# A change to a kernel

A Trainium2 kernel in raw Bass. Each change is traced through the code before it is run; then its result is given, and at the end why.

## The inputs

The reference program's inputs, by name, type and shape:

~~~text
x: float32 [8, 112, 256]
ctx_1024: float32 [8, 375, 256]
g_xattn: float32 [2]
g_ffn: float32 [2]
L0_xattn_Wq: float32 [256, 256]
L0_xattn_Wkv: float32 [256, 512]
L0_xattn_Wp: float32 [256, 256]
L0_xattn_bp: float32 [256]
L0_xattn_ln_g: float32 [16]
L0_xattn_ln_b: float32 [16]
L0_ffn_weight: float32 [256, 256]
L0_ffn_aux_weight1: float32 [256, 256]
L0_ffn_aux_weight2: float32 [256, 256]
L0_ffn_bias: float32 [256]
L1_xattn_Wq1: float32 [256, 512]
L1_xattn_Wk1: float32 [256, 512]
L1_xattn_Wv1: float32 [256, 512]
L1_xattn_Wk2: float32 [256, 512]
L1_xattn_Wv2: float32 [256, 512]
L1_xattn_Wo: float32 [512, 256]
L1_xattn_bo: float32 [256]
L1_ffn_gate_w: float32 [8, 256]
L1_ffn_gate_up_proj: float32 [8, 2048, 256]
L1_ffn_down_proj: float32 [8, 256, 1024]
~~~

## The kernel

This version passes the check below. Parts that the changes do not touch are left out, as marked.

~~~python
import numpy as np
import concourse.bass as bass
from concourse import mybir
from contextlib import ExitStack
F = mybir.dt.float32
FR = mybir.dt.float32r
I32 = mybir.dt.int32
U32 = mybir.dt.uint32
ALU = mybir.AluOpType
ACT = mybir.ActivationFunctionType
AX = mybir.AxisListType
NB, NQ, NC, D = 8, 112, 375, 256
H0, H1 = 16, 8
NT = NB * NQ
NE, NI = 8, 1024
KT1 = [(0, 112), (112, 125), (237, 125), (362, 125)]
KT0 = [(0, 125), (125, 125), (250, 125)]
EPS = 1e-5
class Queue:
    def __init__(self, sem):
        self.sem, self.n, self.items, self.guard = sem, 0, [], []
    def put(self, make, *waits):
        self.n += 1
        self.items.append((make, flat(waits), (self.sem, 1)))
        return (self.sem, self.n)
    def dma(self, count, make, *waits):
        count.n += 16
        self.items.append((make, flat(waits), (count.sem, 16)))
        return (count.sem, count.n)
    def control(self, make):
        self.items.append((make, None, None))
    def issue(self, eng):
        seen = [{}]
        for make, waits, inc in self.items:
            if waits is None:
                make(eng, seen)
                continue
            for sem, value in waits:
                if seen[-1].get(sem.name, 0) < value:
                    eng.wait_ge(sem, value)
                    seen[-1][sem.name] = value
            make(eng).then_inc(*inc)
def f_(ap):
    return ap.bitcast(F)
def matmul3(e, out, a, b, start, stop):
    (ah, al), (bh, bl) = a, b
    e.matmul(out, ah, bh, start=start, stop=False)
    e.matmul(out, ah, bl, start=False, stop=False)
    return e.matmul(out, al, bh, start=False, stop=stop)
class Count:
    def __init__(self, sem):
        self.sem, self.n = sem, 0
def flat(x):
    if x is None:
        return []
    if isinstance(x, list) or (isinstance(x, tuple) and not (len(x) == 2 and isinstance(x[1], int))):
        return [t for y in x for t in flat(y)]
    return [x]
class Ring:
    def __init__(self, slots):
        self.slots, self.idle, self.free = list(slots), list(range(len(slots))), [[] for _ in slots]
    def take(self):
        k = self.idle.pop(0)
        return self.slots[k], self.free[k], k
    def release(self, k, *tokens):
        self.free[k] = flat(tokens)
        self.idle.append(k)
def build(nc, A, out):
    ctx = ExitStack()
    with ctx:
        def sb(name, shape, dt=F):
            return ctx.enter_context(nc.sbuf_tensor(name, shape, dt))
        def sem(name):
            return ctx.enter_context(nc.semaphore(name))
        def overlay(size, *groups):
            made = {}
            for group in groups:
                with ExitStack() as own:
                    for name, n, dt in group:
                        made[name] = own.enter_context(nc.sbuf_tensor(name, [128, n], dt))
            sb(groups[0][0][0] + "_all", [128, size])
            return made
        pe, act, dve, pool, sp = (Queue(sem(n)) for n in ("s_pe", "s_act", "s_dve", "s_pool", "s_sp"))
        ps = ctx.enter_context(nc.psum_tensor("ps", [128, 8, 512], F))
        ident = sb("ident", [128, 128])
        X = sb("X", [NQ, NB, D])
        XN = sb("XN", [NQ, NB, D])
        st = sb("st", [NQ, NB, 6])
        mv = sb("mv", [NQ, NB, 2])
        ve = sb("ve", [NQ, NB])
        rstd = sb("rstd", [NQ, NB])
        mhalf = sb("mhalf", [128, 48])
        gt = sb("gt", [128, 4])
        tg = sb("tg", [128, 4])
        w1n = ("Wq1", "Wk1", "Wv1", "Wk2", "Wv2")
        B = overlay(30720,
# ... lines 97 to 104 left out
        def tile(name, *shape):
            a = B[name][0:shape[0], :]
            if len(shape) == 3:
                a = a.rearrange("p (a b) -> p a b", a=shape[1])
            if len(shape) == 4:
                a = a.rearrange("p (a b c) -> p a b c", a=shape[1], b=shape[2])
            return a
        CT, ZT = tile("CT", 128, 2, 3000), tile("ZT", 128, 1024)
        QM = [tile(f"QM{i}", 128, H0, NQ) for i in range(2)]
# ... lines 114 to 116 left out
        KK = [tile(f"KK{i}", 128, 8, 488) for i in range(2)]
        QL = [tile(f"QL{i}", 128, 2, 8, NQ) for i in range(2)]
        VV = [tile(f"VV{i}", 125, 4, 512) for i in range(2)]
        W1 = {n: tile(n, 128, 2, 512) for n in w1n}
        WO = tile("WO", 128, 4, 256)
        WR, WL = [B[f"WR{i}"] for i in range(3)], [B[f"WL{i}"] for i in range(3)]
        WH = [B[f"WH{i}"] for i in range(2)]
        WS, XGf = overlay(3584, [("WS", 3584, F)], [("XGf", 2048, FR)]).values()
        XTf, XTo = overlay(1792, [("XT", 1792, F)], [("XTo", 1536, FR)]).values()
        XT = XTf[:, :].rearrange("p (a b) -> p a b", a=2)
        def cols(o, a, b):
            return WS[:, o:o + a * b].rearrange("p (a b) -> p a b", a=a)
        Wq0, Wkv, Wp = cols(0, 2, 256), cols(512, 2, 512), cols(1536, 2, 256)
        FW = [cols(2048 + 512 * i, 2, 256) for i in range(3)]
        GW = sb("GW", [128, 2, NE])
# ... lines 132 to 134 left out
        PF = sb("P", [128, 1536])
        P = PF[0:NQ, :].rearrange("p (a b) -> p a b", a=3)
        PT = sb("PT", [128, 8, 448])
# ... lines 138 to 147 left out
        def load(q, make, *waits):
            nsem[0] += 1
            return q.dma(Count(sem(f"s_in{nsem[0]}")), make, *waits)
        l_x = load(sp, lambda e: e.dma_start(X[:, :, :], A["x"].rearrange("b p d -> p b d")))
        l_wq = load(sp, lambda e: e.dma_start(Wq0[:, :, :], A["L0_xattn_Wq"].rearrange("(k p) n -> p k n", p=128)))
# ... lines 153 to 170 left out
        xs = nc.dram_tensor("xs", [NE * NT, D], F).ap()
        ys = nc.dram_tensor("ys", [NE * NT, D], F).ap()
        c_z = dve.put(lambda e: e.memset(ZT, 0.0))
        n_z = Count(sem("s_zero"))
        zeroed = []
        def zero_fill(*waits):
            for dst in (xs, ys):
                dz = dst.rearrange("(p r) d -> p (r d)", p=128)
                for i in range(14):
                    t = sp.dma(n_z, lambda e, i=i, dz=dz: e.dma_start(dz[:, i * 1024:(i + 1) * 1024], ZT), c_z, waits)
            zeroed.append(t)
        c_id0 = pool.put(lambda e: e.memset(ident[:, :], 0.0))
        c_id = pool.put(lambda e: e.affine_select(out=ident[:, :], in_=ident[:, :], compare_op=ALU.not_equal,
                                                  fill=1.0, base=0, pattern=[[-1, 128]], channel_multiplier=1), c_id0)
        c_mh = pool.put(lambda e: e.memset(mhalf[:, :], -0.5))
        c = pool.put(lambda e: e.iota(mi[:, 0:1], pattern=[[0, 1]], base=0, channel_multiplier=1))
        c = dve.put(lambda e: e.tensor_scalar(mi[:, 1:2], mi[:, 0:1], 16, None, ALU.bitwise_and), c)
        c = dve.put(lambda e: e.tensor_copy(mk[:, 0:1], mi[:, 1:2]), c)
# ... lines 189 to 192 left out
        for i in range(2):
            c = pool.put(lambda e, i=i: e.memset(V0[i], 0.0))
            v0h = V0[i].rearrange("p b (h d) -> p (b h) d", d=32)
            c_v1.append(pool.put(lambda e, v0h=v0h: e.memset(v0h[:, :, 16:17], 1.0), c))
            c_kp.append(dve.put(lambda e, i=i: e.tensor_copy(K0[i][:, :, 375:376], ZT[:, 0:8].unsqueeze(2)), c_z))
        c_tg = act.put(lambda e: e.activation(tg[:, :], gt[:, :], ACT.Tanh), l_gx, l_gf)
        c_g4 = dve.put(lambda e: e.tensor_scalar(G4, G, 4.0, None, ALU.mult), l_gb)
        c_b4 = dve.put(lambda e: e.tensor_scalar(B4, Bt, 4.0, None, ALU.mult), l_gb2)
        def center(W, load_tok):
            toks = []
            for k in range(2):
                w = W[:, k, 0:256].rearrange("p (h d) -> p h d", d=16)
                s, u = S2[:, 0:16], S2[:, 16:32]
                a = dve.put(lambda e, w=w, s=s: e.tensor_reduce(s, w, AX.X, ALU.add), load_tok, toks)
                b = dve.put(lambda e, s=s, u=u: e.tensor_scalar(u, s, 1.0 / 16, None, ALU.mult), a, toks)
                c = dve.put(lambda e, w=w, u=u: e.tensor_tensor(
                    w, w, u.unsqueeze(2).to_broadcast([128, 16, 16]), ALU.subtract), b)
                toks = [c]
            return toks
# ... lines 212 to 216 left out
        def later(fn):
            pending.append(fn)
        def run_pending():
            now, pending[:] = pending[:], []
            for fn in now:
                fn()
        def norm_stats(b, *waits):
            a = dve.put(lambda e: e.bn_stats(st[:, b, :], X[:, b, :]), waits)
            a = dve.put(lambda e: e.bn_aggr(mv[:, b, :], st[:, b, :]), a, waits)
            a = pool.put(lambda e: e.tensor_scalar(ve[:, b:b + 1], mv[:, b, 1:2], EPS, None, ALU.add), a)
            rsw[b] = pool.put(lambda e: e.tensor_tensor(rstd[:, b:b + 1], ve[:, b:b + 1], mhalf[0:NQ, 0:1], ALU.pow),
                              a, c_mh)
        def norm_apply(b):
            xnw[b] = dve.put(lambda e: e.tensor_scalar(XN[:, b, :], X[:, b, :], mv[:, b, 0:1], rstd[:, b:b + 1],
                                                       ALU.subtract, ALU.mult), rsw[b], xnr.get(b))
# ... lines 232 to 238 left out
            def copied():
                c = act.put(lambda e: e.activation(XT[:, :, b * NQ:(b + 1) * NQ],
                                                   ps[:, bk, 0:2 * NQ].rearrange("p (k n) -> p k n", k=2), ACT.Copy),
                            t, xtr.get(b))
                misc.release(r, c)
                xtw[b] = c
# ... lines 245 to 248 left out
        def head_norm(get, n, g, be_, store):
            st_ = {}
            def products():
# ... lines 252 to 254 left out
                def squares():
# ... lines 256 to 258 left out
                    def stats():
                        b = dve.put(lambda e: e.tensor_reduce(
                            ss[0:n, i, :], sq[0:n, i, :].rearrange("p (h d) -> p h d", d=16), AX.X, ALU.add), a, fr)
                        d = pool.put(lambda e: e.tensor_scalar(sv[0:n, i, :], ss[0:n, i, :], 1.0 / 16, EPS,
                                                               ALU.mult, ALU.add), b, fr)
                        d = pool.put(lambda e: e.tensor_tensor(sr[0:n, i, :], sv[0:n, i, :], mhalf[0:n, 0:16],
                                                               ALU.pow), d, c_mh)
                        st_["sq"] = (i, ri, k, rk, b, c, d)
                    later(stats)
                later(squares)
            def scaled():
                i, ri, k, rk, b, c, d = st_["sq"]
                v = kn[0:n, k, :].rearrange("p (h d) -> p h d", d=16)
                a = dve.put(lambda e: e.tensor_tensor(
                    v, v, sr[0:n, i, :].unsqueeze(2).to_broadcast([n, 16, 16]), ALU.mult), c, d)
                sqq.release(ri, a, b)
                a = pool.put(lambda e: e.tensor_tensor(kn[0:n, k, :], kn[0:n, k, :], g[0:n, :], ALU.mult),
                             a, l_gb, c_g4)
                a = pool.put(lambda e: e.tensor_tensor(kn[0:n, k, :], kn[0:n, k, :], be_[0:n, :], ALU.add),
                             a, l_gb2, c_b4)
                st_["kn"] = (k, rk, a)
            def parts():
# ... lines 281 to 283 left out
                if g is G:
                    o = KHL[0:n, s, :, :].rearrange("p g (r v d) -> p g r v d", r=2, v=2)
                    hi, lo = o[:, :, :, 0, :], o[:, :, :, 1, :]
                else:
                    o = KHL[0:n, s, :, :].rearrange("p g (v r d) -> p g v r d", r=2, v=2)
                    hi, lo = o[:, :, 0, :, :], o[:, :, 1, :, :]
                a = act.put(lambda e: e.activation(hi.bitcast(FR), x, ACT.Copy), a, hfr)
                def low():
                    c = dve.put(lambda e: e.tensor_tensor(lo, x, hi, ALU.subtract), a, hfr)
                    knq.release(rk, a, c)
                    store([a, c], s, rs)
# ... lines 295 to 297 left out
        def at(step, fn):
            events.setdefault(step, []).append(fn)
        def kv_plan(b):
            buf = b % 2
            qk[b], vv[b] = [], []
            lct = l_ct[0 if b < 1 else 1]
            hl = {}
            def key_products(j):
                off = b * NC + j * 125
                bk, fr, r = misc.take()
                for k in range(2):
                    t = pe.put(lambda e, k=k: e.matmul(ps[0:125, bk, 0:256], CT[:, k, off:off + 125],
                                                       Wkv[:, k, 0:256], start=(k == 0), stop=(k == 1)),
                               lct, w_kv, fr)
                return bk, r, t
            def query_products():
                bk, fr, r = misc.take()
                for k in range(2):
                    t = pe.put(lambda e, k=k: e.matmul(ps[0:NQ, bk, 0:256], XT[:, k, b * NQ:(b + 1) * NQ],
                                                       Wq0[:, k, :], start=(k == 0), stop=(k == 1)),
                               xtw[b], w_q, fr)
                xtr[b] = t
                return bk, r, t
            def values(j):
# ... lines 322 to 327 left out
                def copied():
                    v = act.put(lambda e: e.activation(
                        V0[buf][:, j, :].rearrange("p (h d) -> p h d", d=32)[:, :, 0:16],
                        ps[0:125, bk, 0:256].rearrange("p (h d) -> p h d", d=16), ACT.Copy),
                        t, c_v1, vfree[b - 2] if b > 1 else None)
                    misc.release(r, v)
                    vv[b].append(v)
                later(copied)
            def spread(j, c):
                tok, s, rs = hl[j]
                m = NQ if j is None else 125
                bk, fr, r = misc.take()
                for g in range(4):
# ... lines 341 to 346 left out
                def copied():
# ... lines 348 to 351 left out
                        def second():
                            w.append(dve.put(lambda e: e.tensor_scalar(
                                qv[:, 4 * c:4 * c + 4, 1, :], src, mk[:, 1:2], None, ALU.mult), t, c_mk, w, free_))
                            misc.release(r, w)
                            qk[b].extend(w)
# ... lines 357 to 359 left out
                    if c == 0:
                        w = act.put(lambda e: e.activation(o, src, ACT.Copy), t, free_)
                    else:
                        w = dve.put(lambda e: e.tensor_copy(o, src), t, free_)
                    misc.release(r, w)
# ... lines 365 to 367 left out
            for j, when in ((0, -8), (1, -4), (None, 0), (2, 4)):
                get = query_products if j is None else (lambda j=j: key_products(j))
                n, g, be_ = (NQ, G4, B4) if j is None else (125, G, Bt)
                steps = head_norm(get, n, g, be_, lambda tok, s, rs, j=j: hl.update({j: (tok, s, rs)}))
                for fn, d in zip(steps, (0, 5, 7)):
# ... lines 373 to 378 left out
            for j, when in enumerate((5, 8, 13)):
                at(base + when, lambda j=j: values(j))
        def kv1_gen(b, over):
            n, buf = NB + b, b % 2
            kf = [sfree[n - 2], over]
            qk[n], vv[n] = [], []
            xb = XT[:, :, b * NQ:(b + 1) * NQ]
            if b < 2:
                qk[n].append(dve.put(lambda e: e.tensor_copy(KK[buf][:, :, 487:488], mhalf[:, 0:8].unsqueeze(2)),
                                     kf, c_mh))
            for f in range(4):
# ... lines 390 to 398 left out
                def copied(f=f, bk=bk, r=r, t=t):
                    half_ = [(slice(64 * i, 64 * i + 64), slice(64 - 64 * i, 128 - 64 * i)) for i in range(2)]
                    a = [act.put(lambda e, i=i, hi=hi: e.activation(
                        KK[buf][hi, 2 * f + i, 0:487], ps[hi, bk, 0:487], ACT.Copy), t, kf)
                        for i, (hi, lo) in enumerate(half_)]
                    c = [dve.put(lambda e, i=i, hi=hi, lo=lo: e.tensor_tensor(
                        KK[buf][lo, 2 * f + i, 0:487], ps[hi, bk, 0:487], f_(KK[buf][hi, 2 * f + i, 0:487]),
                        ALU.subtract), a[i], kf) for i, (hi, lo) in enumerate(half_)]
                    qk[n].extend(a + c)
                    misc.release(r, c)
# ... lines 409 to 411 left out
            for f in range(4):
                for k in range(2):
                    t = pe.put(lambda e, k=k, f=f, bk=bk: e.matmul(
                        ps[:, bk, f * NQ:(f + 1) * NQ], W1["Wq1"][:, k, f * 128:(f + 1) * 128], xb[:, k, :],
                        start=(k == 0), stop=(k == 1)), fr, l_w1["Wq1"], xtw[b])
            qf = [kf, vfree[n - 2]] if b == 0 else kf
            def q_copied(bk=bk, r=r, t=t):
                for i in range(2):
# ... lines 420 to 432 left out
            yield
            vf = [vfree[n - 2], over, zeroed]
            for j in range(4):
                bk, fr, r = misc.take()
                rows = NQ if j == 0 else 125
                for k in range(2):
                    if j == 0:
# ... lines 440 to 442 left out
                        xtr[b] = t
                    else:
                        off = b * NC + (j - 1) * 125
                        t = pe.put(lambda e, k=k, bk=bk, off=off: e.matmul(
                            ps[0:125, bk, :], CT[:, k, off:off + 125], W1["Wv2"][:, k, :],
                            start=(k == 0), stop=(k == 1)), fr, l_w1["Wv2"], l_ct)
                def v_copied(j=j, bk=bk, r=r, t=t, rows=rows):
                    c = act.put(lambda e: e.activation(VV[buf][0:rows, j, :], ps[0:rows, bk, :], ACT.Copy), t, vf)
                    misc.release(r, c)
                    vv[n].append(c)
                later(v_copied)
                yield
        SR, TR = Ring([0, 1]), Ring([2, 3])
        PR, PTR = Ring([0, 1, 2]), Ring(range(8))
        MR = Ring([0, 1, 2])
# ... lines 458 to 460 left out
        HA = S2[:, 2048:2496].rearrange("p (i c n) -> p i c n", i=2, c=2)
        HB = S2[:, 2496:2944].rearrange("p (i c n) -> p i c n", i=2, c=2)
        def shape_of(n):
            return (0, n, H0, KT0, 4, NC) if n < NB else (1, n - NB, H1, KT1, 2, NQ + NC)
        def stage_s(n, h):
            layer, b, heads, kts, group, nk = shape_of(n)
            buf = b % 2
            bk, fr, r = SR.take()
            if layer == 0:
                t = pe.put(lambda e: e.matmul(ps[0:NQ, bk, 0:376], QM[buf][:, h, :], K0[buf][:, h // 2, :],
                                              start=True, stop=True), fr, qk[n], c_kp)
            else:
                for v in range(2):
                    t = pe.put(lambda e, v=v: e.matmul(ps[0:NQ, bk, 0:488], QL[buf][:, v, h, :], KK[buf][:, h, :],
# ... lines 475 to 481 left out
            if layer == 0:
                a = act.put(lambda e: e.activation(P[:, p, 0:nk], ps[0:NQ, bk, 0:nk], ACT.Exp,
                                                   bias=nm[:, m:m + 1]), a, pfr)
            else:
                a = act.put(lambda e: e.activation(P[:, p, 0:nk], ps[0:NQ, bk, 0:nk], ACT.Exp,
                                                   bias=nm[:, m:m + 1], accum_out=rsum[:, buf, h:h + 1]),
# ... lines 488 to 491 left out
        def stage_t(n, h):
# ... lines 493 to 501 left out
            if h % 2 == 0 or (layer == 0 and h % 4 != 1):
                c = act.put(lambda e: e.activation(PT[0:125, s, 0:w], ps[0:125, bk, 0:w], ACT.Copy), t, pfr)
            else:
                c = dve.put(lambda e: e.tensor_copy(PT[0:125, s, 0:w], ps[0:125, bk, 0:w]), t, pfr)
            TR.release(r, c)
            info[("t", n, h)] = (c, s, sr_)
        def stage_v(n, h0):
            layer, b, heads, kts, group, nk = shape_of(n)
            buf = b % 2
            if layer == 0:
                for j, (o, w) in enumerate(kts):
                    for i in range(group):
                        h = h0 + i
                        c, s, sr_ = info[("t", n, h)]
                        t = pe.put(lambda e, j=j, i=i, s=s, h=h: e.matmul(
                            ps[32 * i:32 * i + 32, 4, (h // 4) * NQ:(h // 4) * NQ + NQ],
                            V0[buf][:, j, h * 32:h * 32 + 32], PT[0:125, s, j * NQ:(j + 1) * NQ],
                            start=(j == 0), stop=(j == 2), tile_position=(0, 32 * i)), c, obfree[0], vv[n])
            else:
                for i in range(group):
                    h = h0 + i
# ... lines 523 to 534 left out
        def residual(b, bk, bi, gi, t, r, tanh=False):
# ... lines 536 to 539 left out
            def added(a=a):
                a = dve.put(lambda e: e.scalar_tensor_tensor(X[:, b, :], tt[:, i, :], tg[0:NQ, gi:gi + 1],
                                                             X[:, b, :], ALU.mult, ALU.add), a, c_tg, xnw[b])
                ttf[i] = a
                norm_stats(b, a)
            def tanhed():
                c = act.put(lambda e: e.activation(tt[:, i, :], tt[:, i, :], ACT.Tanh), a)
                later(lambda: added(c))
            if tanh:
                later(tanhed)
            else:
                added()
        def tail_gen(n, t):
            layer, b, heads, kts, group, nk = shape_of(n)
            yield
            if layer == 0:
# ... lines 556 to 570 left out
                misc.release(r, a)
            else:
                a = dve.put(lambda e: e.reciprocal(rd[:, 0:8], rsum[:, b % 2, :]), info[("p", n, 7)][0], awt[0])
                a = dve.put(lambda e: e.tensor_tensor(
# ... lines 575 to 580 left out
            yield
            nt = 2 if layer == 0 else 4
            bk2, fr, r = misc.take()
            for i in range(nt):
# ... lines 585 to 591 left out
            bk3, fr, r = misc.take()
            W, lw, bi, gi = (Wp, l_wp, 0, 0) if layer == 0 else (WO, l_wo, 2, 1)
            for i in range(nt):
                t = pe.put(lambda e, i=i: e.matmul(ps[0:NQ, bk3, 0:256], aT[:, i * NQ:(i + 1) * NQ], W[:, i, :],
# ... lines 596 to 599 left out
            yield
            for _ in range(2 if layer == 0 else 0):
                yield
            norm_apply(b)
# ... lines 604 to 613 left out
            for stage, dst, free_ in ((0, HA[:, i], haf), (1, HB[:, i], hbf)):
# ... lines 615 to 624 left out
                if stage == 0:
                    xtr[b] = t
                else:
                    haf[i] = t
                cur, src = c, dst
# ... lines 630 to 639 left out
            yield
            for _ in range(2 if layer == 0 else 0):
                yield
            norm_apply(b)
            yield
            transposed(b)
        R = {n: sb("r_" + n, [NQ, NB, NE]) for n in ("p", "e1", "o1", "e2", "o2", "p2", "m", "t", "u")}
        r1 = {n: sb("q_" + n, [NQ, NB]) for n in ("mx", "z", "v1", "v2", "a", "b", "w1", "w2", "s1", "s2", "d")}
        i1, i2 = sb("i1", [NQ, NB], U32), sb("i2", [NQ, NB], U32)
        cnt = sb("cnt", [NQ, NE], I32)
        dec = sb("dec", [NQ, NE])
        ebase = sb("ebase", [NQ, NE])
        base_ = sb("base", [NQ, 2, NE])
        ebi = sb("ebi", [NQ, 2, NE], I32)
        tri, ones = sq[0:NQ, 0, 0:NQ], sq[0:NQ, 1, 0:NQ]
        n_sc = Count(sem("s_scatter"))
        con, base_tok, scattered, w_toks = {}, [None], [None], []
        V = lambda f, *w: dve.put(f, *w)
        def router_constants():
            c1 = pool.put(lambda e: e.iota(ebi[:, 0, :], pattern=[[NT, NE]], base=0, channel_multiplier=0))
            c2 = pool.put(lambda e: e.iota(ebi[:, 1, :], pattern=[[-1, NE]], base=NE, channel_multiplier=0))
            c1 = pool.put(lambda e: e.tensor_copy(ebase[:, :], ebi[:, 0, :]), c1)
            con["dec"] = pool.put(lambda e: e.tensor_copy(dec[:, :], ebi[:, 1, :]), c2)
            base_tok[0] = pool.put(lambda e: e.tensor_copy(base_[:, 0, :], ebase[:, :]), c1)
            con["ones"] = c3 = pool.put(lambda e: e.memset(ones[:, :], 1.0), qk[NB - 1])
            con["tri"] = pool.put(lambda e: e.affine_select(out=tri[:, :], in_=ones[:, :], compare_op=ALU.is_ge,
                                                            fill=0.0, base=-1, pattern=[[1, NQ]],
                                                            channel_multiplier=-1), c3)
        def route(b):
            r = {n: R[n][:, b, :] for n in R}
            q = {n: r1[n][:, b:b + 1] for n in r1}
            bk, fr, rr = misc.take()
            for k in range(2):
                t = pe.put(lambda e, k=k: e.matmul(ps[0:NQ, bk, 0:8], XT[:, k, b * NQ:(b + 1) * NQ], GW[:, k, :],
                                                   start=(k == 0), stop=(k == 1)), xtw[b], l_gw, fr)
            yield
            a = V(lambda e: e.tensor_reduce(q["mx"], ps[0:NQ, bk, 0:8], AX.X, ALU.max), t)
            a = V(lambda e: e.tensor_scalar(r["t"], ps[0:NQ, bk, 0:8], q["mx"], None, ALU.subtract), a)
            misc.release(rr, a)
            a = act.put(lambda e: e.activation(r["u"], r["t"], ACT.Exp), a)
            yield
            a = V(lambda e: e.tensor_reduce(q["z"], r["u"], AX.X, ALU.add), a)
            a = V(lambda e: e.reciprocal(q["d"], q["z"]), a)
            a = V(lambda e: e.tensor_scalar(r["p"], r["u"], q["d"], None, ALU.mult), a)
            def first_of(src, v, eq, mx, oh, a):
                a = V(lambda e: e.tensor_reduce(v, src, AX.X, ALU.max), a)
                a = V(lambda e: e.scalar_tensor_tensor(eq, src, v, dec[:, :], ALU.is_equal, ALU.mult), a, con["dec"])
                a = V(lambda e: e.tensor_reduce(mx, eq, AX.X, ALU.max), a)
                return V(lambda e: e.tensor_scalar(oh, eq, mx, None, ALU.is_equal), a)
            a = first_of(r["p"], q["v1"], r["e1"], q["a"], r["o1"], a)
            a = V(lambda e: e.scalar_tensor_tensor(r["p2"], r["o1"], -2.0, r["p"], ALU.mult, ALU.add), a)
            yield
            a = first_of(r["p2"], q["v2"], r["e2"], q["b"], r["o2"], a)
            m_tok = V(lambda e: e.tensor_tensor(r["m"], r["o1"], r["o2"], ALU.add), a)
            yield
            bk2, fr, rr2 = misc.take()
            pe.put(lambda e: e.matmul(ps[0:NQ, bk2, 0:8], tri[:, :], r["m"], start=True, stop=True),
                   m_tok, con["tri"], fr)
            t = pe.put(lambda e: e.matmul(ps[0:NQ, bk2, 8:16], ones[:, :], r["m"], start=True, stop=True),
                       con["ones"])
            a = V(lambda e: e.tensor_tensor(q["s1"], q["v1"], q["v2"], ALU.add), m_tok)
            a = V(lambda e: e.reciprocal(q["s2"], q["s1"]), a)
            V(lambda e: e.tensor_tensor(q["w1"], q["v1"], q["s2"], ALU.mult), a)
            w_toks.append(V(lambda e: e.tensor_tensor(q["w2"], q["v2"], q["s2"], ALU.mult), a))
            yield
            i, j = b % 2, 1 - b % 2
            a = V(lambda e: e.tensor_tensor(r["u"], ps[0:NQ, bk2, 0:8], base_[:, i, :], ALU.add), t, base_tok[0])
            c = V(lambda e: e.tensor_tensor(base_[:, j, :], ps[0:NQ, bk2, 8:16], base_[:, i, :], ALU.add),
                  t, base_tok[0], a)
            misc.release(rr2, c)
            base_tok[0] = c
            slots = []
            for oh, s_, i_ in ((r["o1"], q["a"], i1), (r["o2"], q["b"], i2)):
                a = V(lambda e, oh=oh: e.tensor_tensor(r["t"], r["u"], oh, ALU.mult), a)
                a = V(lambda e, s_=s_: e.tensor_reduce(s_, r["t"], AX.X, ALU.add), a)
                a = V(lambda e, s_=s_, i_=i_: e.tensor_copy(i_[:, b:b + 1], s_), a)
                slots.append(a)
            for i_, tok in zip((i1, i2), slots):
                scattered[0] = pool.dma(n_sc, lambda e, i_=i_: e.indirect_dma_start(
                    xs, bass.IndirectOffsetOnAxis(ap=i_[:, b:b + 1], axis=0), XN[:, b, :], None),
                    tok, xnw[b], zeroed)
        lag_t, lag_v = 2, 4
        items = [(n, h) for n in range(2 * NB) for h in range(shape_of(n)[2])]
        first = {n: items.index((n, 0)) for n in range(2 * NB)}
        for b in range(NB):
            kv_plan(b)
        at(first[1] + 1, lambda: zero_fill(qk[1]))
        for b in range(NB):
            g, base = [None], first[NB + b - 1]
            def begin(b=b, g=g):
                g[0] = kv1_gen(b, qk[NB - 1] if b < 2 else [])
            def more(g=g):
                next(g[0], None)
            whens = (0, 2, 4, 5, 7, 9, 10, 12, 14) if b == 0 else (0, 1, 2, 3, 4, 4, 5, 6, 7)
            at(base + whens[0], begin)
            for w in whens:
                at(base + w, more)
        at(first[NB] + 1, router_constants)
        pre_free = []
        at(first[2 * NB - 1], lambda: pre_free.append((pe.sem, pe.n)))
        tails = []
        for s in range(min(events), len(items) + lag_v + 1):
            run_pending()
            if 0 <= s < len(items):
                stage_s(*items[s])
            if 0 <= s - lag_t < len(items):
                stage_t(*items[s - lag_t])
            if 0 <= s - lag_v < len(items):
                n2, h2 = items[s - lag_v]
                group = shape_of(n2)[4]
                if h2 % group == group - 1:
                    g = stage_v(n2, h2 - group + 1)
                    if g is not None:
                        next(g)
                        tails.append(g)
            for g in list(tails):
                if next(g, 0) == 0:
                    tails.remove(g)
            for fn in events.get(s, ()):
                fn()
        big_free = [vfree[2 * NB - 1]]
        wfree_ = {i: pre_free if i < 5 else big_free for i in range(6)}
        while tails or pending:
            run_pending()
            for g in list(tails):
                if next(g, 0) == 0:
                    tails.remove(g)
        big_free = [(pe.sem, pe.n)]
        wfree_[5] = big_free
        xt3 = list(xtw.values())
        ln3 = list(xnw.values())
        w_sem = [Count(sem(f"s_wg{i}")) for i in range(9)]
        wraw, wl = {}, {}
        wread = {}
        def load_expert(e_):
            i = e_ % 3
            for c, (o, n, src) in enumerate(((0, 2048, A["gupT"][e_, :, 0:2048]), (2048, 2048, A["gupT"][e_, :, 2048:4096]),
                                             (4096, 2048, A["dwnT"][e_]))):
                wraw[(e_, c)] = sp.dma(w_sem[3 * i + c], lambda e, o=o, n=n, src=src: e.dma_start(WR[i][:, o:o + n], src),
                                       wfree_[min(3 * e_ + c, 5)] if e_ < 2 else big_free, wread.get(e_ - 3))
        def split_piece(e_, c, first_=False):
            cs = slice(c * 1024, (c + 1) * 1024)
            w, l, h = WR[e_ % 3][:, cs], WL[e_ % 3][:, cs], WH[e_ % 2][:, cs]
            a = act.put(lambda e: e.activation(h, w, ACT.Copy), wraw[(e_, c // 2)], wread.get(e_ - 2))
            q = pool if c % 2 and not first_ else dve
            b = q.put(lambda e: e.tensor_tensor(l, w, f_(h), ALU.subtract), a)
            wl.setdefault(e_, {})[c] = b
        load_expert(0)
        load_expert(1)
        load_expert(2)
        n_tok = V(lambda e: e.tensor_tensor(cnt[:, :], base_[:, 0, :], ebase[:, :], ALU.subtract), base_tok[0])
        sct = scattered[0]
        n_xg = [Count(sem(f"s_xg{i}")) for i in range(5)]
        n_y = [Count(sem(f"s_y{i}")) for i in range(4)]
        begun = [(dve.sem, dve.n), (act.sem, act.n)]
        PTf = PT[:, :, :].rearrange("p a b -> p (a b)")
        HS = PTf[:, 0:1024]
        SG, H32 = (PTf[:, o:o + 1024].rearrange("p (a b) -> p a b", a=2) for o in (1024, 2048))
        HT = HTf[:, 0:3072].rearrange("p (j v n) -> p j v n", j=3, v=2)
        HTo = (HTf[:, 3072:4096], XTo[:, 0:1024])
        XGT = XGf[:, :].rearrange("p (j v n) -> p j v n", j=2, v=2)
        XGTo = XTo[:, 1024:1536].rearrange("p (v n) -> p v n", v=2)
        YS = cols(2048, 4, 256)
        XG = PF[:, 0:1280].rearrange("p (a b) -> p a b", a=5)
        pairs, slots_h = Ring([(0, 1), (2, 3), (4, 7)]), Ring([0, 1, 2])
        halves = Ring([0, 1])
        ybank = [list(begun), list(begun)]
        for ring in (pairs, slots_h, halves):
            ring.free = [list(begun) for _ in ring.free]
        xgfree, xtf, ysf, tl, unit = {}, {}, {}, {}, {}
        def tile_load(row, xi):
            return sp.dma(n_xg[xi], lambda e: e.dma_start(XG[:, xi, :], xs[row:row + 128, :]),
                          sct, xgfree.get(xi), big_free)
        def load_pair(e_):
            tl[e_] = [tile_load(e_ * NT + t_ * 128, 2 * (e_ % 2) + t_) for t_ in range(2)]
        def x_in(e_):
            j = e_ % 2
            (bk, _), fr, r = pairs.take()
            for t_ in range(2):
                for k in range(2):
                    t = pe.put(lambda e, k=k, t_=t_: e.transpose(
                        ps[:, bk, k * 256 + t_ * 128:k * 256 + t_ * 128 + 128],
                        XG[:, 2 * j + t_, k * 128:(k + 1) * 128], ident[:, :]), tl[e_], fr)
                xgfree[2 * j + t_] = t
            a = act.put(lambda e: e.activation(XGT[:, j, 0, :], ps[:, bk, :], ACT.Copy), t, xtf.get(j), begun)
            c = dve.put(lambda e: e.tensor_tensor(XGT[:, j, 1, :], ps[:, bk, :], f_(XGT[:, j, 0, :]), ALU.subtract),
                        a, xtf.get(j))
            pairs.release(r, c)
            tl[("x", e_)] = [a, c]
        def up(e_, dc):
            j = e_ % 2
            banks, fr, r = pairs.take()
            for part_ in range(2):
                for c2 in range(2):
                    for k in range(2):
                        o = k * 2048 + part_ * 1024 + (2 * dc + c2) * 128
                        t = pe.put(lambda e, k=k, o=o, part_=part_, c2=c2: matmul3(
                            e, ps[:, banks[part_], c2 * 256:(c2 + 1) * 256],
                            [WH[e_ % 2][:, o:o + 128], WL[e_ % 3][:, o:o + 128]],
                            [XGT[:, j, v, k * 256:(k + 1) * 256] for v in range(2)], k == 0, k == 1),
                            tl[("x", e_)], fr, wl[e_][o // 1024])
                if part_ == 0:
                    tgate = t
            if dc == 3:
                xtf[j] = t
            i, hfr, rh = halves.take()
            s_ = act.put(lambda e: e.activation(SG[:, i, :], ps[:, banks[0], :], ACT.Silu), tgate, hfr)
            m = dve.put(lambda e: e.tensor_tensor(H32[:, i, :], SG[:, i, :], ps[:, banks[1], :], ALU.mult),
                        s_, t, hfr)
            pairs.release(r, s_, m)
            unit[(e_, dc)] = (i, rh, m)
        def up_split(e_, dc):
            i, rh, m = unit[(e_, dc)]
            s_, fr, r = slots_h.take()
            a = act.put(lambda e: e.activation(HT[:, s_, 0, :], H32[:, i, :], ACT.Copy), m, fr)
            c = dve.put(lambda e: e.tensor_tensor(HT[:, s_, 1, :], H32[:, i, :], f_(HT[:, s_, 0, :]), ALU.subtract),
                        a, fr)
            halves.release(rh, a, c)
            unit[(e_, dc)] = (s_, r, [a, c])
        def down(e_, dc):
            s_, r, toks = unit[(e_, dc)]
            last = []
            for t_ in range(2):
                for c2 in range(2):
                    o, w = c2 * 256 + t_ * 128, 4096 + (2 * dc + c2) * 256
                    t = pe.put(lambda e, t_=t_, c2=c2, o=o, w=w: matmul3(
                        e, ps[:, 5 + t_, 0:256], [HT[:, s_, v, o:o + 128] for v in range(2)],
                        [WH[e_ % 2][:, w:w + 256], WL[e_ % 3][:, w:w + 256]],
                        dc == 0 and c2 == 0, dc == 3 and c2 == 1), toks, ybank[t_], wl[e_][4 + dc // 2])
                last.append(t)
            slots_h.release(r, t)
            if dc == 3:
                for t_ in range(2):
                    y_out(last[t_], 5 + t_, 2 * (e_ % 2) + t_, e_ * NT + t_ * 128)
        def y_out(t, bk, i, row):
            if i % 2:
                c = act.put(lambda e: e.activation(YS[:, i, :], ps[:, bk, 0:256], ACT.Copy), t, ysf.get(i))
            else:
                c = dve.put(lambda e: e.tensor_copy(YS[:, i, :], ps[:, bk, 0:256]), t, ysf.get(i))
            ybank[bk - 5] = [c]
            ysf[i] = sp.dma(n_y[i], lambda e: e.dma_start(ys[row:row + 128, :], YS[:, i, :]), c)
        def extra_tile(e_, t_):
            row = e_ * NT + t_ * 128
            l = tile_load(row, 4)
            for k in range(2):
                t = pe.put(lambda e, k=k: e.transpose(ps[:, 5, k * 128:(k + 1) * 128],
                                                      XG[:, 4, k * 128:(k + 1) * 128], ident[:, :]), l, ybank[0],
                           (act.sem, act.n), (dve.sem, dve.n))
            xgfree[4] = t
            a = act.put(lambda e: e.activation(XGTo[:, 0, :], ps[:, 5, 0:256], ACT.Copy), t)
            c = dve.put(lambda e: e.tensor_tensor(XGTo[:, 1, :], ps[:, 5, 0:256], f_(XGTo[:, 0, :]), ALU.subtract), a)
            hs = []
            for q in range(2):
                for part_ in range(2):
                    bk = 2 * q + part_
                    for k in range(2):
                        o = k * 2048 + part_ * 1024 + q * 512
                        t = pe.put(lambda e, k=k, o=o, bk=bk: matmul3(
                            e, ps[:, bk, :], [XGTo[:, v, k * 128:(k + 1) * 128] for v in range(2)],
                            [WH[e_ % 2][:, o:o + 512], WL[e_ % 3][:, o:o + 512]], k == 0, k == 1), c, a)
                s_ = act.put(lambda e, q=q: e.activation(SG[:, q, :], ps[:, 2 * q, :], ACT.Silu), t)
                hs.append(dve.put(lambda e, q=q: e.tensor_tensor(
                    HS[:, q * 512:(q + 1) * 512], SG[:, q, :], ps[:, 2 * q + 1, :], ALU.mult), s_, t))
            cs = []
            for q, bk in ((0, 4), (1, 7)):
                for k in range(4):
                    kk = 4 * q + k
                    t = pe.put(lambda e, kk=kk, k=k, bk=bk: e.transpose(
                        ps[:, bk, k * 128:(k + 1) * 128], HS[:, kk * 128:(kk + 1) * 128], ident[:, :]), hs[q])
                o = slice(q * 512, (q + 1) * 512)
                a = act.put(lambda e, o=o, bk=bk: e.activation(HTo[0][:, o], ps[:, bk, :], ACT.Copy), t)
                c = dve.put(lambda e, o=o, bk=bk: e.tensor_tensor(HTo[1][:, o], ps[:, bk, :], f_(HTo[0][:, o]),
                                                                  ALU.subtract), a)
                cs.append([a, c])
            for k in range(8):
                t = pe.put(lambda e, k=k: matmul3(
                    e, ps[:, 6, 0:256], [HTo[v][:, k * 128:(k + 1) * 128] for v in range(2)],
                    [WH[e_ % 2][:, 4096 + k * 256:4352 + k * 256], WL[e_ % 3][:, 4096 + k * 256:4352 + k * 256]],
                    k == 0, k == 7), cs[k // 4], ybank[1])
            y_out(t, 6, 2 * (e_ % 2) + 1, row)
        engines = (pe, act, dve, sp)
        def skip_unless(count_above, e_, body):
            counts = [c for c in n_xg + n_y]
            before = [(q, q.n) for q in engines] + [(c, c.n) for c in counts]
            for q in engines:
                def begin(eng, seen, q=q):
                    if seen[-1].get(n_tok[0].name, 0) < n_tok[1]:
                        eng.wait_ge(*n_tok)
                        seen[-1][n_tok[0].name] = n_tok[1]
                    v = eng.value_load(cnt[0:1, e_:e_ + 1], min_val=0, max_val=NT)
                    g = ExitStack()
                    g.enter_context(eng.If(v > count_above))
                    q.guard.append(g)
                    seen.append(dict(seen[-1]))
                q.control(begin)
            body()
            delta = [(c, n, c.n) for c, n in before]
            for q in engines:
                own = [(q, dict_n(before, q), q.n)]
                if q is sp:
                    own += [d for d in delta if d[0] in counts]
                def end(eng, seen, q=q, own=own):
                    q.guard.pop().close()
                    seen.pop()
                    with eng.Else():
                        for c, a_, b_ in own:
                            if b_ > a_:
                                eng.wait_ge(c.sem, a_)
                                eng.sem_inc(c.sem, b_ - a_)
                q.control(end)
        def dict_n(before, q):
            return [n for c, n in before if c is q][0]
        def overflow(e_, t_):
            def body():
                extra_tile(e_, t_)
                if t_ < 6:
                    overflow(e_, t_ + 1)
            skip_unless(128 * t_, e_, body)
        def all_over():
            toks = [(q.sem, q.n) for q in (pe, act, dve)]
            for ring in (pairs, slots_h, halves):
                for f in ring.free:
                    f += toks
            for k in (0, 1):
                ybank[k] = ybank[k] + toks
        load_pair(0)
        load_pair(1)
        for c in range(6):
            split_piece(0, c, True)
        x_in(0)
        units = [(e_, dc) for e_ in range(NE) for dc in range(4)]
        for i in range(len(units) + 2):
            if i < len(units):
                e_, dc = units[i]
                up(e_, dc)
                if dc == 2 and e_ + 1 < NE:
                    x_in(e_ + 1)
                    if e_ + 2 < NE:
                        load_pair(e_ + 2)
            if 1 <= i <= len(units):
                up_split(*units[i - 1])
            if i >= 2:
                p_, pdc = units[i - 2]
                down(p_, pdc)
                if pdc == 3:
                    overflow(p_, 2)
                    all_over()
                    wread[p_] = (pe.sem, pe.n)
                    if p_ + 3 < NE:
                        load_expert(p_ + 3)
            if i < len(units) and dc >= 1 and e_ + 1 < NE:
                split_piece(e_ + 1, 2 * dc - 2)
                split_piece(e_ + 1, 2 * dc - 1)
        ylast = list(ysf.values())
        n_g = [Count(sem(f"s_g{i}")) for i in range(4)]
        n_o = Count(sem("s_out"))
        yfree = {}
        ot = None
        Y2 = XT.rearrange('p a b -> p (a b)')[:, 0:1024].rearrange('p (a b) -> p a b', a=4)
        OUT = X
        for b in range(NB):
            g = []
            for c_, i_ in enumerate((i1, i2)):
                s_ = (2 * b + c_) % 4
                g.append(pool.dma(n_g[s_], lambda e, b=b, s_=s_, i_=i_: e.indirect_dma_start(
                    Y2[0:NQ, s_, :], None, ys, bass.IndirectOffsetOnAxis(ap=i_[:, b:b + 1], axis=0)),
                    ylast, yfree.get(s_)))
            s0, s1 = (2 * b) % 4, (2 * b + 1) % 4
            i = b % 2
            a = V(lambda e, b=b, i=i, s0=s0: e.tensor_scalar(tt[:, i, :], Y2[0:NQ, s0, :], r1["w1"][:, b:b + 1], None,
                                                             ALU.mult), g[0], w_toks, yfree.get("t%d" % i),
                  ttf[i])
            a = V(lambda e, b=b, i=i, s1=s1: e.scalar_tensor_tensor(
                tt[:, i, :], Y2[0:NQ, s1, :], r1["w2"][:, b:b + 1], tt[:, i, :], ALU.mult, ALU.add), a, g[1])
            yfree[s0] = yfree[s1] = a
            a = V(lambda e, b=b, i=i: e.scalar_tensor_tensor(X[:, b, :], tt[:, i, :], tg[0:NQ, 3:4], X[:, b, :],
                                                             ALU.mult, ALU.add), a)
            yfree["t%d" % i] = a
            ot = sp.dma(n_o, lambda e, b=b: e.dma_start(out[b, :, :], X[:, b, :]), a)
        sp.control(lambda eng, seen: eng.wait_ge(*ot))
        sp.control(lambda eng, seen: [eng.wait_ge(*y) for y in ylast])
        block = ctx.enter_context(nc.Block())
        block.sync(lambda e: sp.issue(e))
        block.gpsimd(lambda e: pool.issue(e))
        block.scalar(lambda e: act.issue(e))
        block.vector(lambda e: dve.issue(e))
        block.tensor(lambda e: pe.issue(e))
def kernel(**inputs):
    import concourse.bacc as _bacc
    from concourse.bass_utils import run_bass_kernel_spmd as _run
    a = {k: np.asarray(v) for k, v in inputs.items()}
    host = {n: a[n] for n in a if n not in ("ctx_1024", "L0_xattn_ln_g", "L0_xattn_ln_b", "L1_ffn_gate_w",
                                            "L1_ffn_gate_up_proj", "L1_ffn_down_proj")}
    host["ctxT"] = a["ctx_1024"].reshape(NB * NC, D).T
    host["lng16"] = np.tile(a["L0_xattn_ln_g"], 16)
    host["lnb16"] = np.tile(a["L0_xattn_ln_b"], 16)
    host["gate_wT"] = a["L1_ffn_gate_w"].T
    host["gupT"] = a["L1_ffn_gate_up_proj"].reshape(NE, 2 * NI, 2, 128).transpose(0, 3, 2, 1).reshape(NE, 128, 4096)
    host["dwnT"] = a["L1_ffn_down_proj"].reshape(NE, D, 8, 128).transpose(0, 3, 2, 1).reshape(NE, 128, 2048)
    nc = _bacc.Bacc("TRN2", target_bir_lowering=False, num_devices=1)
    arrays, args = {}, {}
    for name, v in host.items():
        v = np.ascontiguousarray(v)
        arrays[f"in_{name}"] = v
        args[name] = nc.dram_tensor(f"in_{name}", v.shape, mybir.dt.from_np(v.dtype), kind="ExternalInput").ap()
    out = nc.dram_tensor("out_0", (NB, NQ, D), F, kind="ExternalOutput").ap()
    build(nc, args, out)
    r = _run(nc, [arrays], core_ids=[0])
    return r.results[0]["out_0"]
~~~

## The check

Each version is built for the chip and then run in the instruction-level simulator with its race detector on. The run must end, and the outputs must be finite and agree with the reference within bounds. A version can fail by a data race, a semaphore race, a deadlock, NaN or inf, wrong values, a read of memory that it has not written, or a refusal by the build. The simulator fills memory that was never written with NaN and refuses most reads of bytes that still belong to an earlier tile.

## Change 1, to the kernel above

~~~diff
--- before.py
+++ after.py
@@ -771,10 +771,12 @@
         w_sem = [Count(sem(f"s_wg{i}")) for i in range(9)]
         wraw, wl = {}, {}
         wread = {}
-        def load_expert(e_):
+        def load_expert(e_, chunks=(0, 1, 2)):
             i = e_ % 3
             for c, (o, n, src) in enumerate(((0, 2048, A["gupT"][e_, :, 0:2048]), (2048, 2048, A["gupT"][e_, :, 2048:4096]),
                                              (4096, 2048, A["dwnT"][e_]))):
+                if c not in chunks:
+                    continue
                 wraw[(e_, c)] = sp.dma(w_sem[3 * i + c], lambda e, o=o, n=n, src=src: e.dma_start(WR[i][:, o:o + n], src),
                                        wfree_[min(3 * e_ + c, 5)] if e_ < 2 else big_free, wread.get(e_ - 3))
         def split_piece(e_, c, first_=False):
@@ -785,8 +787,7 @@
             b = q.put(lambda e: e.tensor_tensor(l, w, f_(h), ALU.subtract), a)
             wl.setdefault(e_, {})[c] = b
         load_expert(0)
-        load_expert(1)
-        load_expert(2)
+        load_expert(1, (0, 1))
         n_tok = V(lambda e: e.tensor_tensor(cnt[:, :], base_[:, 0, :], ebase[:, :], ALU.subtract), base_tok[0])
         sct = scattered[0]
         n_xg = [Count(sem(f"s_xg{i}")) for i in range(5)]
@@ -812,6 +813,8 @@
                           sct, xgfree.get(xi), big_free)
         def load_pair(e_):
             tl[e_] = [tile_load(e_ * NT + t_ * 128, 2 * (e_ % 2) + t_) for t_ in range(2)]
+        def load_ahead(e_):
+            tl[("over", e_)] = xgfree[4] = tile_load(e_ * NT + 256, 4)
         def x_in(e_):
             j = e_ % 2
             (bk, _), fr, r = pairs.take()
@@ -880,12 +883,12 @@
             ysf[i] = sp.dma(n_y[i], lambda e: e.dma_start(ys[row:row + 128, :], YS[:, i, :]), c)
         def extra_tile(e_, t_):
             row = e_ * NT + t_ * 128
-            l = tile_load(row, 4)
+            l = tl[("over", e_)] if t_ == 2 else tile_load(row, 4)
             for k in range(2):
                 t = pe.put(lambda e, k=k: e.transpose(ps[:, 5, k * 128:(k + 1) * 128],
                                                       XG[:, 4, k * 128:(k + 1) * 128], ident[:, :]), l, ybank[0],
                            (act.sem, act.n), (dve.sem, dve.n))
-            xgfree[4] = t
+            xgfree[4] = [t, l]
             a = act.put(lambda e: e.activation(XGTo[:, 0, :], ps[:, 5, 0:256], ACT.Copy), t)
             c = dve.put(lambda e: e.tensor_tensor(XGTo[:, 1, :], ps[:, 5, 0:256], f_(XGTo[:, 0, :]), ALU.subtract), a)
             hs = []
@@ -962,8 +965,12 @@
                     f += toks
             for k in (0, 1):
                 ybank[k] = ybank[k] + toks
+        act.put(lambda e: e.activation(ve[:, 0:1], mhalf[0:NQ, 0:1], ACT.Silu), (pool.sem, pool.n))
         load_pair(0)
+        load_ahead(0)
         load_pair(1)
+        load_expert(1, (2,))
+        load_expert(2)
         for c in range(6):
             split_piece(0, c, True)
         x_in(0)
@@ -984,6 +991,8 @@
                 if pdc == 3:
                     overflow(p_, 2)
                     all_over()
+                    if p_ + 1 < NE:
+                        load_ahead(p_ + 1)
                     wread[p_] = (pe.sem, pe.n)
                     if p_ + 3 < NE:
                         load_expert(p_ + 3)
~~~

### Trace

1. Diff by hunk.
   - `load_expert` gains `chunks`, with `continue` for the others. It touches WR0..2 and semaphores `w_sem[3*i+c]`.
   - The calls before `n_tok` become expert 0 in full and expert 1 chunks 0 and 1.
   - `load_ahead(e_)` is new. It reads xs rows `e_*896+256` onward (128 of them), writes XG slot 4 and raises `n_xg[4]`.
   - `extra_tile` takes the preloaded token at `t_ == 2` and sets `xgfree[4] = [t, l]`.
   - Before the loop come one ACT Silu into `ve[:,0:1]`, then pair 0, ahead 0, pair 1, expert 1 chunk 2 and expert 2.
   - After `all_over()`, `load_ahead(p_+1)` runs for p_ 0..6.

2. Do the split weight loads keep their gates? Expert 0 uses `wfree_` indices 0, 1, 2, and expert 1 chunks 0 and 1 use 3 and 4. All five are `pre_free`, as before. Expert 1 chunk 2 has `min(5,5)` = 5, which was rebound to the final `big_free`. Expert 2 takes `big_free` directly, and `wread.get(-1)` is None. `big_free` is a fixed token computed earlier, so issuing these loads later changes neither value. Each (slot, chunk) semaphore still counts 16 for its first load: `w_sem[5]` for (1,2) and `w_sem[6..8]` for expert 2.

3. Is each `wraw` key present when it is read? `split_piece(0, c, True)` reads (0,0..2). Expert 1 pieces are split at i=1, 2, 3, and pieces 4 and 5 use (1,2), recorded before the loop. Expert 2 pieces start at i=5. All three experts have every key.

4. The new ACT instruction waits for `(pool.sem, pool.n)`. Pool puts each add 1, so that value needs every prior Pool put to have completed. Those include all printed writes of `ve` (`tensor_scalar` into `ve[:, b:b+1]`) and all its reads (the `pow`). The tails have drained in the `while tails or pending` loop, so no later `norm_stats` exists. Later Pool puts are splits on WL. `mhalf` was filled by `c_mh`, a Pool put under the same wait, and is only read here. Shapes are [112,1] on both sides in fp32 SBUF, which ScalarE may read and write. Silu(-0.5) is finite and nobody reads the result. The bias is left at its default, as in the existing Silu into SG.

5. Could this ACT wait hold up Pool itself? The awaited Pool puts precede it and depend on ACT work already queued ahead of it. Pool's scatters wait on DVE slot tokens, `xnw` and `zeroed`. The zero-fill DMAs sit on sp before the expert loads. No edge returns to this ACT instruction. `act.n` rises by one before the loop, and all later tokens and the `before` snapshots are computed from the new number.

6. `load_ahead(0)`: is its memory clear and its source written? XG slot 4 is PF columns 1024..1279. PF holds the P ring of three 512-column slots, and this lands in ring slot 2. The DMA waits for `big_free`, the final PE count before the experts, the same gate used for slots 0..3. Exp writes into P feed PE work in that count; the transpose lines in `stage_t` are left out. On the source side, `sct` is the last of 16 scatters: `n_sc` must reach 256, a full total, so no partial count can satisfy it. The scatters wait for `zeroed`, so unassigned xs rows are zeros, not NaN. The largest row is 7*896+256+128 = 6656, below 7168.

7. Loading outside the `If` changes the semaphore arithmetic. For expert 0, `n_xg[4].n` = 16 before `overflow(0, 2)`. The body at `t_=2` adds nothing to it, while `t_=3..6` add 64, giving 80. The outer delta is (16, 80).
   - Skip (count ≤ 256): sp's Else does `wait_ge(c.sem, 16)`, which also proves the ahead load landed, then increments by 64. PE skips too and raises its own semaphore through its full delta.
   - Count 257..384: PE waits for 16 before its transposes. sp enters the outer branch and skips at `t_=3`, where its Else again waits for 16 before adding 64. PE's wait for 16 therefore cannot be met by the artificial increment instead of the data.
   - Deeper: the `t_=3` load waits for `[t, l]`, PE's transposes and count 16, and raises to 32. `t_=4`, 5 and 6 follow to 80.

8. Does the second ahead load overwrite slot 4 too early? After `overflow(0,2)`, `xgfree[4]` is `[t6, l6]` with l6 = 80. `load_ahead(1)` waits for both and raises to 96. If expert 0 overflowed, t6 follows the real slot 4 reads, or a PE Else increment made after waiting for PE's earlier count. If it was skipped, sp itself waited for the expert 0 load, so the two DMA writes to slot 4 are ordered. A middle expert, p_=3: the ahead load for e_=4 begins from 320, reaches 336, and its overflow ends at 400. The last, e_=7, begins at 560, reaches 576 and ends at 640; p_=7 queues no further ahead load.

9. Does inherited `seen` state drop a wait? `skip_unless` pushes a copy and pops it at the end. A token known outside remains truly known inside, since semaphores only rise. Values learned inside are discarded by the pop, so `load_ahead(1)` reissues its waits for t6 and 80.

10. Can sp stall in a cycle? `load_ahead(p_+1)` blocks sp until PE passes t6 of expert p_. At that point (i = 4p_+5) sp has already issued the y stores of p_, pair p_+2 (queued at dc 2 of p_), and the weights through p_+2. PE's earlier work is up to `up(p_+1, 1)` and `down(p_, 3)`, and it needs only those. ACT's next splits are for expert p_+2, already loaded. The next items on sp, `load_expert(p_+3)` and then pair p_+3 queued at i = 4p_+6, are used later. For p_ 5 and 6 no expert load follows, and the same reasoning holds.

11. Is the key right and the lifetime single? `tl[("over", e_)]` is stored for 0 before the loop and for 1..7 at the end of experts 0..6, always before `overflow(e_, 2)`. Only `extra_tile` reads slot 4. Final gathers use XT, not PF. No semaphore or tensor is added, so space is unchanged.

12. Weighing: no printed line gives a fault. The riskiest access is the now unconditional DMA write to XG slot 4 across skipped experts. It is closed by the Else's `eng.wait_ge(c.sem, a_)` together with `xgfree[4] = [t, l]`. Residual doubt lies in left-out lines that might use `ve` or P in another way. The forecast is that the version passes.

Verdict before the run: it passes the check (chance of passing: 90 in 100).

### Result

The version passed the check.

## Why change 1 passed

A near version failed with a data race:

~~~text
RaceCondition: Single-core race (core 0)
READ(P) without proper synchronization with prior op WRITE(P) that updates s_xg4 to 352, but this READ only waited on s_xg4 >= 272. The prior op is SDMA packets on HWDGE queue of SP (qSPDynamicHW) engines 0,1,2,3,4,5,6,7,8,9,10,11,12,13,14,15 (#90 on engine 0).
Prior Instruction I-599 :  SP DMACopy wait:S[s_xg4]>=336 out=[dt.float32@P_set+1024:[[1536, 128], [1, 256]]] in=[dt.float32@xs_set+1212416:[[256, 128], [1, 256]]] queue=qSPDynamicHW mode=Copy oob_is_err=True cce_op=AluOpType.bypass single_packet=False ant_dge_precooked=True  update:S[s_xg4]+=16
[cut]
~~~

From that version to this one:

~~~diff
--- before.py
+++ after.py
@@ -814,4 +814,6 @@
         def load_pair(e_):
             tl[e_] = [tile_load(e_ * NT + t_ * 128, 2 * (e_ % 2) + t_) for t_ in range(2)]
+        def load_ahead(e_):
+            tl[("over", e_)] = xgfree[4] = tile_load(e_ * NT + 256, 4)
         def x_in(e_):
             j = e_ % 2
@@ -828,6 +830,4 @@
             pairs.release(r, c)
             tl[("x", e_)] = [a, c]
-            tl[("over", e_)] = xgl = tile_load(e_ * NT + 256, 4)
-            xgfree[4] = xgl
         def up(e_, dc):
             j = e_ % 2
@@ -968,4 +968,5 @@
         act.put(lambda e: e.activation(ve[:, 0:1], mhalf[0:NQ, 0:1], ACT.Silu), (pool.sem, pool.n))
         load_pair(0)
+        load_ahead(0)
         load_pair(1)
         load_expert(1, (2,))
@@ -991,4 +992,6 @@
                     overflow(p_, 2)
                     all_over()
+                    if p_ + 1 < NE:
+                        load_ahead(p_ + 1)
                     wread[p_] = (pe.sem, pe.n)
                     if p_ + 3 < NE:
~~~

The weakest place is XG slot 4: one buffer that now receives every expert's third tile ahead of the branch that reads it. It holds because `load_ahead(p_ + 1)` is queued only after `overflow(p_, 2)`, and its DMA waits for `xgfree[4] = [t, l]`, set by the last `extra_tile`. On a skipped branch, the Else's `eng.wait_ge(c.sem, a_)` keeps both counts honest.

The near version issued the load inside `x_in(e_)`. `x_in(5)` runs at dc 2 of expert 4 (i = 18), but `overflow(4, 2)` comes at i = 21. `xgfree[4]` then held tokens from expert 3's overflow and said nothing about expert 4's coming read.

Counted by hand, its expert 4 load raises `s_xg4` to 272, `overflow(3, 2)` takes it to 336, and expert 5's load takes it to 352. The message shows these numbers: the write waits for 336 and updates to 352, while the read waits only for 272. Its source offset 1212416 / 256 is row 4736 = 5*896 + 256. The reader is likely expert 4's transpose of slot 4; the message does not name it.

The deciding rule comes from the code: a buffer's next load must be ordered after its previous reader, here by a wait.

On a chip. No chip run of this version is shown, and a pass in the simulator leaves that open.

The trace in hindsight. The forecast was right. Step 8 decided it, with step 7: the next write to slot 4 waits for t6, the token of the previous overflow's last slot 4 transpose, and for the DMA count, on taken and skipped branches alike. The recount agrees: 16 and 80 for expert 0, 96 for the second ahead load, 320, 336 and 400 around expert 4, and 560, 576 and 640 for expert 7. Step 6 rested partly on the left-out `stage_t` lines, and step 12 left open unseen uses of `ve` or P; the pass settles both for the simulator only.

To carry over. When a load is hoisted ahead of a conditional reader into a single buffer, check that the next load into it is queued after that reader and waits for its token, on the skipped branch too.
